# A change to a kernel

A Trainium2 kernel in Tile for eight cores. Each change is traced through the code before it is run; then its result is given, and at the end why.

## The inputs

From the reference program:

~~~python
kernel_name = 'mk_seq_preln_d1_jaxref_r8_8e1583'
~~~

The reference program's inputs, by name, type and shape, before any split over the cores:

~~~text
L0_attn_x: bfloat16 [16, 256, 128]
L0_attn_Wq: bfloat16 [128, 128]
L0_attn_bq: bfloat16 [128]
L0_attn_Wk: bfloat16 [128, 128]
L0_attn_bk: bfloat16 [128]
L0_attn_Wv: bfloat16 [128, 128]
L0_attn_bv: bfloat16 [128]
L0_attn_Wo: bfloat16 [128, 128]
L0_attn_bo: bfloat16 [128]
L0_ffn_Wg: bfloat16 [128, 8]
L0_ffn_Ws1: bfloat16 [128, 256]
L0_ffn_Ws3: bfloat16 [128, 256]
L0_ffn_Ws2: bfloat16 [256, 128]
L0_ffn_We1: bfloat16 [8, 128, 256]
L0_ffn_We3: bfloat16 [8, 128, 256]
L0_ffn_We2: bfloat16 [8, 256, 128]
~~~

## The kernel

This version passes the check below.

~~~python
import numpy as np
from concourse import mybir
BF = mybir.dt.bfloat16
HF = mybir.dt.float16
F32 = mybir.dt.float32
ACT = mybir.ActivationFunctionType
OP = mybir.AluOpType
ET = mybir.EngineType
AX = mybir.AxisListType
H, DH, S, D, FF, E = 16, 8, 256, 128, 256, 8
SCALE = 1.0 / float(np.sqrt(DH))
def input_shard_spec():
    return {"L0_attn_x": (("core_a", "core_b", "hbm"), None, None)}
def _constants():
    p = np.arange(128)
    t = np.arange(2)
    pos = np.concatenate([(2 * p[None, :] + t[:, None]).reshape(-1), np.arange(S)]).astype(np.float32)
    inv = (1.0 / 10000.0 ** (np.arange(0, DH, 2, dtype=np.float32) / DH)).astype(np.float32)
    pair = (p % 8) // 2
    freq = np.where(pair % 2 == 0, inv[0], inv[2]).astype(np.float32)
    ang = freq[:, None] * pos[None, :]
    sign = np.where(p % 2 == 0, -1.0, 1.0).astype(np.float32)
    mask = np.zeros((128, 4), np.float32)
    mask[p, (p % 32) // 8] = 1.0
    cs = [np.cos(ang), np.sin(ang) * sign[:, None]]
    return np.concatenate([np.eye(128, dtype=np.float32), mask] + [c[:, S * s:S * s + S] for s in range(2) for c in cs],
                          axis=1).astype(np.float16)
def kernel(tc, ins, outs):
    nc = tc.nc
    V, A, G, T, SP = nc.vector, nc.scalar, nc.gpsimd, nc.tensor, nc.sync
    x = ins["L0_attn_x"]
    out = outs[0]
    cb_d = nc.inline_tensor(_constants(), name="cb_tab")
    with tc.sbuf_pool(name="const", bufs=1) as cp, tc.sbuf_pool(name="work", bufs=2) as wp, \
            tc.psum_pool(name="pM", bufs=2) as pM, tc.psum_pool(name="pA", bufs=1) as pA:
        order_ = tc.manual_schedule(engines={ET.PE, ET.Activation, ET.DVE, ET.Pool, ET.SP})
        order_.__enter__()
        xs = cp.tile([128, 2, 2, 128], BF, name="xs")
        cb = cp.tile([128, 132], HF, name="cb")
        rope = [cp.tile([128, 2, 256], HF, name="rope%d" % s) for s in range(2)]
        W = {n: cp.tile([128, 128], BF, name="W" + n) for n in "qkvo"}
        brow = cp.tile([128, 4, 128], BF, name="brow")
        Wg = cp.tile([128, 8], BF, name="Wg")
        W1 = cp.tile([128, 9, 256], BF, name="W1")
        W3 = cp.tile([128, 9, 256], BF, name="W3")
        W2 = cp.tile([128, 9, 2, 128], BF, name="W2")
        W3s = cp.tile([128, 256], HF, name="W3s")
        def ldx(s):
            SP.dma_start(out=xs[:, s], in_=x[s, :, :].rearrange(("(p t) d -> p t d", "(t p) d -> p t d")[s], t=2))
        def ldw(n):
            SP.dma_start(out=W[n][:], in_=ins["L0_attn_W" + n][:, :])
        ldx(0)
        SP.dma_start(out=cb[:], in_=cb_d[:, 0:132])
        ldw("k")
        ldw("q")
        SP.dma_start(out=rope[0][:].rearrange("p a b -> p (a b)"), in_=cb_d[:, 132:644])
        ldw("v")
        ldx(1)
        ident = cb[:, 0:128]
        warm = cp.tile([128, 128], BF, name="warm")
        tiny = cp.tile([128, 4], F32, name="tiny")
        eps = cp.tile([128, 1], F32, name="eps")
        ones = cp.tile([128, 256], HF, name="ones")
        mhalf = cp.tile([128, 2], F32, name="mhalf")
        va = cp.tile([128, 2, 2, 16, 9], HF, name="va")
        mask = cp.tile([128, 4, 256], HF, name="mask")
        Wsw = {n: cp.tile([128, 128], BF, name="Wsw" + n) for n in "kq"}
        bsw = cp.tile([128, 2, 128], BF, name="bsw")
        G.memset(brow[:, 0:2], 0.0)
        V.memset(brow[:, 2:4], 0.0)
        for i, n in enumerate("kq"):
            G.dma_start(out=brow[0:1, i], in_=ins["L0_attn_b" + n][:].unsqueeze(0))
        SP.dma_start(out=brow[0:1, 2], in_=ins["L0_attn_bv"][:].unsqueeze(0))
        ldw("o")
        SP.dma_start(out=brow[0:1, 3], in_=ins["L0_attn_bo"][:].unsqueeze(0))
        SP.dma_start(out=rope[1][:].rearrange("p a b -> p (a b)"), in_=cb_d[:, 644:1156])
        SP.dma_start(out=Wg[:], in_=ins["L0_ffn_Wg"][:, :])
        SP.dma_start(out=W1[:, 8], in_=ins["L0_ffn_Ws1"][:, :])
        SP.dma_start(out=W3[:, 8], in_=ins["L0_ffn_Ws3"][:, :])
        SP.dma_start(out=W2[:, 8], in_=ins["L0_ffn_Ws2"][:, :].rearrange("(p c) d -> p c d", c=2))
        SP.dma_start(out=W1[:, 0:8], in_=ins["L0_ffn_We1"][:, :, :].rearrange("e d f -> d e f"))
        SP.dma_start(out=W3[:, 0:8], in_=ins["L0_ffn_We3"][:, :, :].rearrange("e d f -> d e f"))
        SP.dma_start(out=W2[:, 0:8], in_=ins["L0_ffn_We2"][:, :, :].rearrange("e (p c) d -> p e c d", c=2))
        V.memset(warm[:], 0.0)
        V.memset(tiny[:], 1.0)
        V.memset(eps[:], 1e-5)
        V.memset(bsw[:], 0.0)
        V.memset(ones[:], 1.0)
        V.memset(mhalf[:], -0.5)
        V.memset(va[:, :, :, :, 8], 1.0)
        A.activation(tiny[:, 2:3], tiny[:, 0:1], ACT.Sqrt)
        def swap_w(n, eng):
            d2 = Wsw[n][:].rearrange("p (a b) -> p a b", b=2)
            s2 = W[n][:].rearrange("p (a b) -> p a b", b=2)
            for b in range(2):
                eng.tensor_copy(d2[:, :, b], s2[:, :, 1 - b])
        bd = bsw[0:1].rearrange("p i (a b) -> p i a b", b=2)
        bs = brow[0:1, 0:2].rearrange("p i (a b) -> p i a b", b=2)
        for b in range(2):
            G.tensor_copy(bd[:, :, :, b], bs[:, :, :, 1 - b])
        swap_w("k", G)
        G.tensor_copy(mask[:], cb[:, 128:132].unsqueeze(2).to_broadcast([128, 4, 256]))
        def pm(name="pm"):
            return pM.tile([128, 512], F32, name="pm")
        warm4 = warm[:].unsqueeze(1).to_broadcast([128, 4, 128])
        gt = [cp.tile([128, 2, 16], F32, name="gt%d" % s) for s in range(2)]
        rp = [cp.tile([128, 2, 8], F32, name="rp%d" % s) for s in range(2)]
        def warmup(n):
            wps = pm()
            for _ in range(n):
                T.matmul(wps[:], warm[:], warm4, start=True, stop=True)
        warmup(6)
        acc = [pA.tile([128, 512], F32, name="acc%d" % s) for s in range(2)]
        xn = [cp.tile([128, 2, 128], HF, name="xn%d" % s) for s in range(2)]
        xnT = [cp.tile([128, 256], HF, name="xnT%d" % s) for s in range(2)]
        rot = {n: [cp.tile([128, 256], HF, name="rot%s%d" % (n, s)) for s in range(2)] for n in "kq"}
        qz = [cp.tile([128, 16, 256], HF, name="qz%d" % s) for s in range(2)]
        V.memset(qz[0][:, 0:4], 0.0)
        st2 = {}
        mv1 = [cp.tile([128, 2, 2], F32, name="mv1%d" % s) for s in range(2)]
        rs1 = [cp.tile([128, 2], F32, name="rs1%d" % s) for s in range(2)]
        def stats1(s):
            mv, rs = mv1[s], rs1[s]
            st = wp.tile([128, 2, 6], F32, name="st1")
            for t in range(2):
                V.bn_stats(st[:, t], xs[:, s, t])
            if s == 1:
                st2["st1"] = st
                return
            for t in range(2):
                V.bn_aggr(mv[:, t], st[:, t])
            if s == 0:
                sd = wp.tile([128, 2], F32, name="sd")
                A.activation(sd[:], mv[:, :, 1], ACT.Sqrt, bias=eps[:])
                A.activation(tiny[:, 3:4], tiny[:, 0:1], ACT.Exp)
                V.reciprocal(rs[:], sd[:])
        def aggr1(t):
            V.bn_aggr(mv1[1][:, t], st2["st1"][:, t])
        def rstd1():
            ve = wp.tile([128, 2], F32, name="ve")
            V.tensor_scalar(ve[:], mv1[1][:, :, 1], 1e-5, None, OP.add)
            G.tensor_tensor(rs1[1][:], ve[:], mhalf[:], OP.pow)
        def norm1(s):
            for t in range(2):
                V.tensor_scalar(xn[s][:, t], xs[:, s, t], mv1[s][:, t, 0:1], rs1[s][:, t:t + 1], OP.subtract, OP.mult)
        def trans(src, dst, eng=None):
            p = pm()
            pb = p[:].bitcast(HF)
            for t in range(2):
                T.transpose(pb[:, t * 128:(t + 1) * 128], src(t), ident)
            if eng is A:
                A.copy(dst[:], pb[:, 0:256])
            else:
                V.tensor_copy(dst[:], pb[:, 0:256])
        def xT(s):
            trans(lambda t: xn[s][:, t], xnT[s])
        pp = {}
        def proj_b(n):
            i = "kq".index(n)
            p = pp[n, 0] = acc[1 - i]
            T.matmul(p[:, 0:256], brow[:, i], ones[:], start=True, stop=False, skip_group_check=True)
        def proj_s(n):
            T.matmul(pp[n, 0][:, 256:512], bsw[:, "kq".index(n)], ones[:], start=False, stop=False,
                     skip_group_check=True)
        def proj_w(n, s):
            if s:
                pp[n, s] = pm()
            p = pp[n, s]
            T.matmul(p[:, 0:256], W[n][:], xnT[s][:], start=bool(s), stop=True, skip_group_check=True)
            T.matmul(p[:, 256:512], Wsw[n][:], xnT[s][:], start=False, stop=True, skip_group_check=True)
        bcol = cp.tile([128, 4], F32, name="bcol")
        bvc = cp.tile([128, 1], BF, name="bvc")
        bo2 = cp.tile([128, 128], HF, name="bo2")
        G.memset(bo2[:], 0.0)
        def bias_cols():
            p = pm()
            rows = [brow[:, 0], bsw[:, 0], brow[:, 1], bsw[:, 1], brow[:, 2]]
            for j, r in enumerate(rows):
                T.matmul(p[:, j:j + 1], r, ones[:, 0:1], start=(j == 0), stop=True, skip_group_check=True)
            V.tensor_copy(bcol[:], p[:, 0:4])
            V.tensor_copy(bvc[:], p[:, 4:5])
        def bias_out():
            p = pm()
            T.matmul(p[0:1, 0:128], bvc[:], W["o"][:], start=True, stop=False, skip_group_check=True)
            T.matmul(p[0:1, 0:128], ones[:, 0:1], brow[:, 3], start=False, stop=True, skip_group_check=True)
            V.tensor_copy(bo2[0:1], p[0:1, 0:128])
        rr = {}
        kc = cp.tile([128, 512], HF, name="kc")
        qc = cp.tile([128, 256], HF, name="qc")
        rr["q", 0] = cp.tile([128, 2, 256], HF, name="rq")
        def ropem(n, s, a, b):
            if (n, s) not in rr:
                rr[n, s] = wp.tile([128, 2, 256], HF, name="r")
            r = rr[n, s]
            if s:
                for h in range(2):
                    V.scalar_tensor_tensor(r[:, h, a:b], pp[n, s][:, 256 * h + a:256 * h + b],
                                           bcol[:, 2 * "kq".index(n) + h:2 * "kq".index(n) + h + 1],
                                           rope[s][:, h, a:b], OP.add, OP.mult)
                return
            pv_ = kc[:].rearrange("p (h c) -> p h c", h=2)
            V.tensor_tensor(r[:, :, a:b], pv_[:, :, a:b], rope[s][:, :, a:b], OP.mult)
        def ropea(n, s, a, b):
            r = rr[n, s]
            V.tensor_tensor(rot[n][s][:, a:b], r[:, 0, a:b], r[:, 1, a:b], OP.add)
        def qgroup(s, g, a=0, n=4, eng=None):
            r = slice(32 * g, 32 * g + 32)
            (eng or V).tensor_tensor(qz[s][r, 4 * g + a:4 * g + a + n],
                                     rot["q"][s][r].unsqueeze(1).to_broadcast([32, n, 256]), mask[r, a:a + n], OP.mult)
        def vproj(s, eng=None):
            p = pm()
            for t in range(2):
                o = p[:, t * 128:(t + 1) * 128]
                T.matmul(o, xnT[s][:, t * 128:(t + 1) * 128], W["v"][:], start=(t == 0), stop=True,
                         skip_group_check=True)
            (A.copy if eng is A else V.tensor_copy)(
                va[:, s, :, :, 0:8], p[:, 0:256].rearrange("p (t h e) -> p t h e", t=2, h=16))
        oT = [cp.tile([128, 256], HF, name="oT%d" % s) for s in range(2)]
        xn2T = [cp.tile([128, 256], HF, name="xn2T%d" % s) for s in range(2)]
        xw = [cp.tile([128, 8, 256], BF, name="xw%d" % s) for s in range(2)]
        o_ = [cp.tile([128, 2, 16, 8], HF, name="o%d" % s) for s in range(2)]
        xn2 = [cp.tile([128, 2, 128], HF, name="xn2%d" % s) for s in range(2)]
        w = [cp.tile([128, 2, 8], HF, name="w%d" % s) for s in range(2)]
        wT = [cp.tile([16, 128], HF, name="wT%d" % s) for s in range(2)]
        wd = [nc.dram_tensor("wd%d" % s, [16, 128], HF) for s in range(2)]
        wB = [cp.tile([128, 2, 8, 128], HF, name="wB%d" % s) for s in range(2)]
        outsb = cp.tile([128, 2, 2, 128], BF, name="outsb")
        ob0 = cp.tile([128, 258], BF, name="ob0")
        V.memset(ob0[:, 256:258], 1.0)
        every = [cp.tile([128, 8, n], BF, name="every%d" % i) for i, n in enumerate((258, 256))]
        pv = [acc[s][:, 0:288].rearrange("p (t h e) -> p t h e", t=2, h=16) for s in range(2)]
        rcs = [cp.tile([128, 2, 16], F32, name="rc%d" % s) for s in range(2)]
        okc = cp.tile([128, 2, 32], HF, name="okc")
        flag = cp.tile([1, 1], mybir.dt.int32, name="flag")
        def m_rec(s, src=None):
            V.reciprocal(rcs[s][:], (pv[s] if src is None else src)[:, :, :, 8])
        def m_check(s):
            rc = rcs[s][:].rearrange("p t h -> p (t h)")
            lo = wp.tile([128, 32], F32, name="lo")
            G.tensor_scalar(lo[:], rc, 1e18, None, OP.is_le)
            hi = wp.tile([128, 32], F32, name="hi")
            G.tensor_scalar(hi[:], rc, 1e-30, None, OP.is_ge)
            G.tensor_tensor(okc[:, s], lo[:], hi[:], OP.mult)
        okm = cp.tile([128, 1], HF, name="okm")
        def m_ok():
            V.tensor_reduce(okm[:], okc[:].rearrange("p s c -> p (s c)"), AX.X, OP.min)
        def m_ok2():
            p = pm()
            T.matmul(p[:, 0:1], ones[:, 0:128], okm[:], start=True, stop=True)
            V.tensor_scalar(ob0[:, 256:257], p[:, 0:1], 127.5, None, OP.is_ge)
        def m_flag():
            mn = wp.tile([1, 1], F32, name="mn")
            V.tensor_reduce(mn[:], every[0][0:1, :, 256], AX.X, OP.min)
            V.tensor_scalar(flag[:], mn[:], 0.5, None, OP.is_lt)
        def m_norm(s, src=None):
            rc = rcs[s]
            V.tensor_tensor(o_[s][:], (pv[s] if src is None else src)[:, :, :, 0:8], rc[:].unsqueeze(3).to_broadcast([128, 2, 16, 8]),
                            OP.mult)
        def m_oT(s, eng=None):
            trans(lambda t: o_[s][:, t].rearrange("p h e -> p (h e)"), oT[s], eng)
        y_ = {}
        def m_res():
            if "all" not in y_:
                y_["all"] = pA.tile([128, 2, 2, 128], F32, name="acc0")
            for s in range(2):
                y_[s] = y_["all"][:, s]
                for t in range(2):
                    T.matmul(y_[s][:, t], ident, xs[:, s, t], start=(s + t == 0), stop=False, skip_group_check=True)
                    T.matmul(y_[s][:, t], ones[:, 0:128], bo2[:], start=False, stop=False, skip_group_check=True)
        def m_wo(s):
            for t in range(2):
                T.matmul(y_[s][:, t], oT[s][:, t * 128:(t + 1) * 128], W["o"][:], start=False, stop=True,
                         skip_group_check=True)
        def m_stats(s, pool=True):
            p = y_[s].rearrange("p t d -> p (t d)")
            mv = wp.tile([128, 2, 2], F32, name="mv2")
            st = wp.tile([128, 2, 6], F32, name="st2")
            for t in range(2):
                V.bn_stats(st[:, t], p[:, t * 128:(t + 1) * 128])
            for t in range(2):
                V.bn_aggr(mv[:, t], st[:, t])
            ve = wp.tile([128, 2], F32, name="ve")
            (G if s and pool else V).tensor_scalar(ve[:], mv[:, :, 1], 1e-5, None, OP.add)
            rs = wp.tile([128, 2], F32, name="rs2")
            if pool:
                G.tensor_tensor(rs[:], ve[:], mhalf[:], OP.pow)
            else:
                sd = wp.tile([128, 2], F32, name="sd2")
                A.activation(sd[:], ve[:], ACT.Sqrt)
                V.reciprocal(rs[:], sd[:])
            st2["mv", s] = (mv, rs)
        def m_xn2(s):
            p = y_[s].rearrange("p t d -> p (t d)")
            mv, rs = st2["mv", s]
            if s == 1:
                nm = wp.tile([128, 2], F32, name="nm")
                V.scalar_tensor_tensor(nm[:], mv[:, :, 0], -1.0, rs[:], OP.mult, OP.mult)
                for t in range(2):
                    A.activation(xn2[s][:, t], p[:, t * 128:(t + 1) * 128], ACT.Identity, bias=nm[:, t:t + 1],
                                 scale=rs[:, t:t + 1])
                return
            for t in range(2):
                V.tensor_scalar(xn2[s][:, t], p[:, t * 128:(t + 1) * 128], mv[:, t, 0:1], rs[:, t:t + 1],
                                OP.subtract, OP.mult)
        def m_x2T(s, eng=None):
            trans(lambda t: xn2[s][:, t], xn2T[s], eng)
        nz = cp.tile([128, 8], BF, name="nz")
        G.memset(nz[:], 1e-20 / 128)
        def m_gate(s):
            pg = pm()
            for t in range(2):
                o = pg[:, t * 8:(t + 1) * 8]
                T.matmul(o, xn2T[s][:, t * 128:(t + 1) * 128], Wg[:], start=(t == 0), stop=(s == 0),
                         skip_group_check=True)
                if s == 1:
                    T.matmul(o, ones[:, 0:128], nz[:], start=False, stop=True, skip_group_check=True)
            st2["g", s] = pg
        def m_top2(s):
            m_top2a(s)
            m_top2b(s)
            m_top2c(s)
        def m_top2a(s):
            pg = st2["g", s]
            g8 = gt[s][:, :, 0:8]
            if s == 0:
                eg = wp.tile([128, 16], F32, name="eg")
                A.activation(eg[:], pg[:, 0:16], ACT.Exp, scale=-1.0)
                e1 = wp.tile([128, 16], F32, name="e1")
                V.tensor_scalar(e1[:], eg[:], 1.0, None, OP.add)
                V.reciprocal(g8, e1[:].rearrange("p (t e) -> p t e", t=2))
            else:
                sg = wp.tile([128, 16], F32, name="sg")
                A.activation(sg[:], pg[:, 0:16], ACT.Silu)
                rx = wp.tile([128, 16], F32, name="rx")
                V.reciprocal(rx[:], pg[:, 0:16])
                st2["x", s] = (sg, rx)
        def m_top2b(s):
            g8 = gt[s][:, :, 0:8]
            if s == 1:
                sg, rx = st2["x", s]
                V.tensor_tensor(g8, sg[:].rearrange("p (t e) -> p t e", t=2),
                                rx[:].rearrange("p (t e) -> p t e", t=2), OP.mult)
            m8 = wp.tile([128, 2, 8], F32, name="m8")
            for t in range(2):
                V.max(m8[:, t], gt[s][:, t, 0:8])
            st2["m", s] = m8
        def m_top2c(s):
            g8 = gt[s][:, :, 0:8]
            m8 = st2["m", s]
            V.tensor_copy(rp[s][:, :, 0:2], m8[:, :, 0:2])
            den = wp.tile([128, 2], F32, name="den")
            V.tensor_tensor(den[:], m8[:, :, 0], m8[:, :, 1], OP.add)
            rd = wp.tile([128, 2], F32, name="rd")
            V.reciprocal(rd[:], den[:])
            rep = wp.tile([128, 2, 16], F32, name="rep")
            for t in range(2):
                V.match_replace(rep[:, t], rp[s][:, t], gt[s][:, t], 0.0)
            df = wp.tile([128, 2, 8], F32, name="df")
            V.tensor_tensor(df[:], g8, rep[:, :, 0:8], OP.subtract)
            V.scalar_tensor_tensor(w[s][:], df[:], 1.0 / 3.0, rd[:].unsqueeze(2).to_broadcast([128, 2, 8]),
                                   OP.mult, OP.mult)
        def m_wT(s):
            p = pm()
            pb = p[:].bitcast(HF)
            T.transpose(pb[0:16, 0:128], w[s][:].rearrange("p t e -> p (t e)"), ident)
            V.tensor_copy(wT[s][:], pb[0:16, 0:128])
            SP.dma_start(out=wd[s][:, :], in_=wT[s][:])
            for t in (0, 1) if s == 0 else (1,):
                SP.dma_start(out=wB[s][:, t, 4:8].rearrange("p e n -> p (e n)"),
                             in_=wd[s][8 * t + 4:8 * t + 8, :].flatten().unsqueeze(0).to_broadcast([128, 512]))
        def x_pool(s, e0, e1, eng, ts=(0, 1)):
            for t in ts:
                eng.tensor_tensor(xw[s][:, e0:e1, t * 128:(t + 1) * 128], wB[s][:, t, e0:e1],
                                  xn2T[s][:, t * 128:(t + 1) * 128].unsqueeze(1).to_broadcast([128, e1 - e0, 128]),
                                  OP.mult)
        def m_xw(s, ep):
            pw = (pM if ep == 0 else pA).tile([128, 2, 256], F32, name="pm" if ep == 0 else "acc1")
            for ei in range(2):
                for t in range(2):
                    e = 2 * ep + ei
                    T.matmul(pw[:, ei, t * 128:(t + 1) * 128], w[s][:, t, e:e + 1].to_broadcast([128, 128]),
                             ident, start=True, stop=True, skip_group_check=True)
            V.tensor_tensor(xw[s][:, 2 * ep:2 * ep + 2], pw[:],
                            xn2T[s][:].unsqueeze(1).to_broadcast([128, 2, 256]), OP.mult)
        def m_xq(s, t, e0):
            pw = (pM if e0 == 0 else pA).tile([128, 4, 128], F32, name="pm" if e0 == 0 else "acc1")
            for ei in range(4):
                T.matmul(pw[:, ei], w[s][:, t, e0 + ei:e0 + ei + 1].to_broadcast([128, 128]), ident,
                         start=True, stop=True, skip_group_check=True)
            n = slice(t * 128, (t + 1) * 128)
            V.tensor_tensor(xw[s][:, e0:e0 + 4, n], pw[:], xn2T[s][:, n].unsqueeze(1).to_broadcast([128, 4, 128]),
                            OP.mult)
        stats1(0)
        norm1(0)
        proj_b("k")
        proj_b("q")
        warmup(1)
        xT(0)
        swap_w("q", V)
        G.memset(qz[0][:, 4:8], 0.0)
        stats1(1)
        G.memset(qz[0][:, 8:12], 0.0)
        proj_s("k")
        qsw = pm()
        T.matmul(qsw[:, 0:256], bsw[:, 1], ones[:], start=True, stop=False, skip_group_check=True)
        T.matmul(pp["q", 0][:, 0:256], W["q"][:], xnT[0][:], start=False, stop=True, skip_group_check=True)
        T.matmul(qsw[:, 0:256], Wsw["q"][:], xnT[0][:], start=False, stop=True, skip_group_check=True)
        proj_w("k", 0)
        A.copy(qc[:], qsw[:, 0:256])
        for a in (0, 128):
            A.copy(kc[:].rearrange("p (h c) -> p h c", h=2)[:, :, a:a + 128],
                   pp["k", 0][:].rearrange("p (h c) -> p h c", h=2)[:, :, a:a + 128])
        V.tensor_tensor(rr["q", 0][:, 0], pp["q", 0][:, 0:256], rope[0][:, 0], OP.mult)
        aggr1(0)
        V.tensor_tensor(rr["q", 0][:, 1], qc[:], rope[0][:, 1], OP.mult)
        ropea("q", 0, 0, 256)
        ropem("k", 0, 0, 128)
        ropea("k", 0, 0, 128)
        qgroup(0, 0, 0, 2)
        aggr1(1)
        rstd1()
        G.memset(qz[0][:, 12:16], 0.0)
        for g in range(4):
            G.memset(qz[1][:, 4 * g:4 * g + 4], 0.0)
        for s in range(2):
            for i in range(8):
                G.memset(gt[s][:, :, 8 + i:9 + i], -1.0 - i)
                if i < 6:
                    G.memset(rp[s][:, :, 2 + i:3 + i], -1.0 - i)
        G.tensor_scalar(W3s[:], W3[:, 8], 1.0 / 3.0, 0.0, OP.mult, OP.add)
        qgroup(0, 0, 2, 2)
        ropem("k", 0, 128, 256)
        ropea("k", 0, 128, 256)
        qgroup(0, 1)
        norm1(1)
        qgroup(0, 2)
        vproj(0, A)
        warmup(5)
        units = [(s, kt, list(range(4 * g, 4 * g + 4))) for s in range(2) for g in range(4) for kt in range(2)]
        with tc.psum_pool(name="pS", bufs=1) as pS:
            ps_ = {}
            wide = (5, 6, 13, 15)
            pe_ = {}
            def score(i, a):
                s, kt, hs = units[i]
                b = (2 * i + a) % 4
                if i not in wide:
                    ps_[i, a] = pS.tile([128, 2, 256], F32, name="ps%d" % b, offset=2048 * b)[:]
                elif a == 0:
                    pair = pS.tile([128, 2, 2, 256], F32, name="pw%d" % b, offset=2048 * b)
                    ps_[i, 0], ps_[i, 1], ps_[i, 2] = pair[:, 0], pair[:, 1], pair[:]
                h = hs[2 * a]
                T.matmul(ps_[i, a], rot["k"][s][:, kt * 128:(kt + 1) * 128], qz[s][:, h:h + 2], start=True, stop=True)
            def expo(i, a):
                if a == 0:
                    pe_[i] = wp.tile([128, 4, 256], BF, name="pe", bufs=3)
                if i not in wide:
                    A.activation(pe_[i][:, 2 * a:2 * a + 2], ps_[i, a], ACT.Exp, scale=SCALE)
                elif a == 1:
                    A.activation(pe_[i][:].rearrange("p (b h) q -> p b h q", h=2), ps_[i, 2], ACT.Exp, scale=SCALE)
            def pvmm(i):
                s, kt, hs = units[i]
                for a, h in enumerate(hs):
                    for qt in range(2):
                        T.matmul(pv[s][:, qt, h], pe_[i][:, a, qt * 128:(qt + 1) * 128],
                                 va[:, s, kt, h], start=(i % 8 == 0 and a + qt == 0),
                                 stop=(kt == 1), skip_group_check=True)
            between_exp = {14: [lambda: m_top2a(0)]}
            between_score = {7: [lambda: pvmm(7)], 13: [lambda: m_gate(0)]}
            after_score = {
                8: [lambda: m_oT(0)],
                9: [lambda: m_wo(0), lambda: m_stats(0)],
                12: [lambda: m_x2T(0)],
            }
            extra = {
                0: [lambda: xT(1), bias_cols, lambda: qgroup(0, 3)],
                1: [lambda: proj_w("k", 1), lambda: ropem("k", 1, 0, 256), lambda: ropea("k", 1, 0, 256)],
                2: [lambda: proj_w("q", 1), lambda: ropem("q", 1, 0, 256), lambda: ropea("q", 1, 0, 256)],
                3: [lambda: vproj(1), lambda: qgroup(1, 0), lambda: qgroup(1, 2, eng=G)],
                4: [bias_out, lambda: qgroup(1, 1)],
                7: [lambda: m_rec(0), lambda: m_norm(0)],
                8: [m_res, lambda: qgroup(1, 3)],
                9: [lambda: m_check(0)],
                10: [lambda: m_xn2(0)],
                14: [lambda: m_top2b(0), lambda: m_top2c(0), lambda: warmup(2)],
            }
            def run(fs):
                for f in fs or ():
                    f()
            for a in range(2):
                score(0, a)
            for a in range(2):
                score(1, a)
            for i in range(16):
                expo(i, 0)
                run(between_exp.get(i))
                expo(i, 1)
                if i + 2 < 16:
                    score(i + 2, 0)
                run(between_score.get(i))
                if i + 2 < 16:
                    score(i + 2, 1)
                run(after_score.get(i))
                if i != 7:
                    pvmm(i)
                run(extra.get(i))
        A.activation(tiny[:, 2:3], tiny[:, 0:1], ACT.Silu)
        order = [(0, 0, 256, (e,)) for e in (8, 0, 1, 2, 3, 4, 5, 6, 7)]
        order += [(1, 0, 256, (8,))]
        for t in range(2):
            order += [(1, t * 128, 128, es) for es in ((0, 1), (2, 3), (4, 5), (6, 7))]
        NU = len(order)
        h1_, h3_, h_, hs_ = {}, {}, {}, {}
        with tc.psum_pool(name="pH", bufs=2) as pH:
            def fill(i, Wt, src, p):
                s, n0, nt, es = order[i]
                v = p[:, 0:len(es) * 2 * nt].rearrange("p (e c n) -> p e c n", e=len(es), c=2)
                for ei, e in enumerate(es):
                    for c in range(2):
                        wt = W3s[:] if e == 8 and Wt is W3 else Wt[:, e]
                        T.matmul(v[:, ei, c], wt.rearrange("p (m c) -> p c m", c=2)[:, c],
                                 src(s, e)[:, n0:n0 + nt], start=True, stop=True, skip_group_check=True)
            def fill1(i):
                if i not in h1_:
                    h1_[i] = pH.tile([128, 512], F32, name="h1")
                fill(i, W1, lambda s, e: xn2T[s], h1_[i])
            def fill3(i):
                if i not in h3_:
                    h3_[i] = pm() if i in (16, 17) else pH.tile([128, 512], F32, name="h3")
                fill(i, W3, lambda s, e: xn2T[s] if e == 8 else xw[s][:, e], h3_[i])
            sl_ = {}
            def silu(i):
                s, n0, nt, es = order[i]
                n = len(es) * 2 * nt
                sl_[i] = []
                parts = 2 if i == NU - 1 else 1
                for j in range(parts):
                    c = slice(j * n // parts, (j + 1) * n // parts)
                    sl = wp.tile([128, 512], BF, name="sl", bufs=6)
                    A.activation(sl[:, c], h1_[i][:, c], ACT.Silu)
                    sl_[i].append((c, sl))
            def act(i, copy=True):
                s, n0, nt, es = order[i]
                n = len(es) * 2 * nt
                if i not in sl_:
                    silu(i)
                if i not in hs_:
                    hs_[i] = wp.tile([128, 512], BF, name="h", bufs=5)
                h = hs_[i]
                src = h3_[i]
                if copy and i in (1, 5, 6, 8, 9, 10, 11, 12, 13, 14):
                    src = wp.tile([128, 512], BF, name="h3c", bufs=3)
                    A.copy(src[:, 0:n], h3_[i][:, 0:n])
                for c, sl in sl_[i]:
                    V.tensor_tensor(h[:, c], src[:, c], sl[:, c], OP.mult)
                h_[i] = h[:, 0:n].rearrange("p (e c n) -> p e c n", e=len(es), c=2)
            def ymm(i):
                s, n0, nt, es = order[i]
                for t in range(nt // 128):
                    tt = n0 // 128 + t
                    for ei, e in enumerate(es):
                        for c in range(2):
                            T.matmul(y_[s][:, tt], h_[i][:, ei, c, t * 128:(t + 1) * 128], W2[:, e, c],
                                     start=False, stop=(e == 7 and c == 1), skip_group_check=True)
            late = []
            def send(k):
                s, t0, nt = ((0, 0, 2), (1, 0, 1), (1, 1, 1))[k]
                ob = ob0[:] if k == 0 else outsb[:, 1, t0]
                last = A.copy(ob[:, 0:128 * nt].rearrange("p (t d) -> p t d", t=nt), y_[s][:, t0:t0 + nt])
                dst = every[0][:] if k == 0 else every[1][64 * t0:64 * t0 + 64]
                pat = "R p f -> S p R f" if k == 0 else "R (q u) f -> S q R (u f)"
                with tc.collective(replica_groups=[list(range(8))], shared_outs=[dst], sems=1) as cc:
                    (recv,) = cc.sems
                    inc = cc.remote_dma_broadcast_einops(dst, ob, remote_sem=recv, repeat=pat, sizes=None if k == 0 else {"u": 2})
                    cc.wait_inc(recv, inc, acquire=[dst])
                o = out[:, :, :].rearrange("(r s) (p t) d -> s p r (t d)", s=2, t=2)[s]
                if k:
                    o = o[64 * t0:64 * t0 + 64]
                late.append((o, dst[:, :, 0:256]))
                if k != 1:
                    for o, src in late:
                        st = SP.dma_start(out=o, in_=src)
                        if k == 2:
                            tc.add_manual_dep(
                                st.ins, last.ins.name,
                                mybir.DependencyInfo(mybir.DependencyClass.Sync, mybir.DependencyReason.DATA),
                                reason="stores follow the last broadcast")
                    late.clear()
            hb = {
                0: [lambda: m_stats(1)],
                1: [lambda: m_xw(0, 1), lambda: m_xn2(1), lambda: m_x2T(1, A), lambda: m_gate(1)],
                4: [lambda: m_top2a(1), lambda: m_top2b(1)],
                5: [lambda: m_top2c(1), m_ok],
                6: [m_ok2],
                8: [lambda: m_xq(1, 0, 0)],
                9: [lambda: send(0), lambda: m_xq(1, 0, 4)],
                10: [lambda: m_xq(1, 1, 0)],
                11: [lambda: m_xq(1, 1, 4)],
                14: [lambda: send(1)],
            }
            fill1(0)
            silu(0)
            m_rec(1)
            m_norm(1)
            m_wT(0)
            m_xw(0, 0)
            fill3(0)
            m_oT(1, A)
            fill1(1)
            fill3(1)
            m_wo(1)
            order_.__exit__(None, None, None)
            order_ = tc.manual_schedule(engines={ET.Pool, ET.SP, ET.DVE})
            order_.__enter__()
            def pool_early():
                m_check(1)
                x_pool(0, 4, 6, G)
                x_pool(0, 6, 8, G)
            hb[1].append(pool_early)
            def safe_attention():
                for s in range(2):
                    acc_ = pm()
                    pvx = acc_[:, 0:288].rearrange("p (t h e) -> p t h e", t=2, h=16)
                    for h in range(16):
                        for qt in range(2):
                            p = pm()
                            T.matmul(p[:, 0:256], qz[s][:, h, qt * 128:(qt + 1) * 128], rot["k"][s][:],
                                     start=True, stop=True, skip_group_check=True)
                            mx = wp.tile([128, 1], F32, name="mx")
                            V.tensor_reduce(mx[:], p[:, 0:256], AX.X, OP.max)
                            nx = wp.tile([128, 1], F32, name="nx")
                            V.tensor_scalar(nx[:], mx[:], -SCALE, None, OP.mult)
                            pr = wp.tile([128, 256], HF, name="pr")
                            A.activation(pr[:], p[:, 0:256], ACT.Exp, scale=SCALE, bias=nx[:])
                            pb = p[:, 256:512].bitcast(HF)
                            for kt in range(2):
                                T.transpose(pb[:, kt * 128:(kt + 1) * 128], pr[:, kt * 128:(kt + 1) * 128], ident)
                            pt = wp.tile([128, 256], HF, name="pt")
                            V.tensor_copy(pt[:], pb[:, 0:256])
                            for kt in range(2):
                                T.matmul(pvx[:, qt, h], pt[:, kt * 128:(kt + 1) * 128], va[:, s, kt, h],
                                         start=(h + qt + kt == 0), stop=(kt == 1), skip_group_check=True)
                    m_rec(s, pvx)
                    m_norm(s, pvx)
                    m_oT(s)
            def redo():
                warmup(60)
                safe_attention()
                m_res()
                for s in range(2):
                    m_wo(s)
                for s in range(2):
                    m_stats(s, pool=False)
                    m_xn2(s)
                    m_x2T(s)
                    m_gate(s)
                    m_top2(s)
                    for ep in range(4):
                        m_xw(s, ep)
                for d in (h1_, h3_, hs_, sl_):
                    d.clear()
                for i in range(NU):
                    fill1(i)
                    fill3(i)
                    act(i, copy=False)
                    ymm(i)
                again = cp.tile([128, 8, 512], BF, name="again")
                V.tensor_copy(outsb[:], y_["all"][:])
                with tc.collective(replica_groups=[list(range(8))], shared_outs=[again[:]], sems=1) as cc:
                    (recv,) = cc.sems
                    inc = cc.remote_dma_broadcast_einops(
                        again[:], outsb[:].rearrange("p s t d -> p (s t d)"), remote_sem=recv,
                        repeat="R p f -> S p R f")
                    cc.wait_inc(recv, inc, acquire=[again[:]])
                o = out[:, :, :].rearrange("(r s) (p t) d -> s p r (t d)", s=2, t=2)[0]
                SP.dma_start(out=o, in_=again[:, :, 0:256])
                for t in range(2):
                    o = out[:, :, :].rearrange("(r s) (t p) d -> s t p r d", s=2, t=2)[1, t]
                    SP.dma_start(out=o, in_=again[:, :, 256 + 128 * t:384 + 128 * t])
            for i in range(NU):
                act(i)
                if i > 0 and i != NU - 3:
                    ymm(i - 1)
                if i + 2 < NU:
                    fill1(i + 2)
                if i == NU - 3:
                    ymm(i - 1)
                for f in hb.get(i, ()):
                    f()
                if i + 2 < NU:
                    fill3(i + 2)
            ymm(NU - 1)
            send(2)
            m_flag()
            rv = nc.values_load(flag[:], min_val=0, max_val=1)
            with tc.If(rv > 0):
                redo()
        order_.__exit__(None, None, None)
~~~

## The check

Each version is built for the chip and then run in the instruction-level simulator with its race detector on. The run must end, and the outputs must be finite and agree with the reference within bounds. A version can fail by a data race, a semaphore race, a deadlock, NaN or inf, wrong values, a read of memory that it has not written, or a refusal by the build. The simulator fills memory that was never written with NaN and refuses most reads of bytes that still belong to an earlier tile. Tile gives a tile its slot at its first write; tiles of one tag take their slots in the order in which the code first writes them, while other ready work may be reordered; a deadlock over slots is found when the kernel is built.

## Change 1, to the kernel above

~~~diff
--- before.py
+++ after.py
@@ -413,12 +413,12 @@
         V.tensor_tensor(rr["q", 0][:, 0], pp["q", 0][:, 0:256], rope[0][:, 0], OP.mult)
         aggr1(0)
         V.tensor_tensor(rr["q", 0][:, 1], qc[:], rope[0][:, 1], OP.mult)
+        aggr1(1)
         ropea("q", 0, 0, 256)
         ropem("k", 0, 0, 128)
+        rstd1()
         ropea("k", 0, 0, 128)
         qgroup(0, 0, 0, 2)
-        aggr1(1)
-        rstd1()
         G.memset(qz[0][:, 12:16], 0.0)
         for g in range(4):
             G.memset(qz[1][:, 4 * g:4 * g + 4], 0.0)
@@ -439,7 +439,7 @@
         units = [(s, kt, list(range(4 * g, 4 * g + 4))) for s in range(2) for g in range(4) for kt in range(2)]
         with tc.psum_pool(name="pS", bufs=1) as pS:
             ps_ = {}
-            wide = (5, 6, 13, 15)
+            wide = (3, 5, 6, 13, 14, 15)
             pe_ = {}
             def score(i, a):
                 s, kt, hs = units[i]
@@ -465,7 +465,7 @@
                         T.matmul(pv[s][:, qt, h], pe_[i][:, a, qt * 128:(qt + 1) * 128],
                                  va[:, s, kt, h], start=(i % 8 == 0 and a + qt == 0),
                                  stop=(kt == 1), skip_group_check=True)
-            between_exp = {14: [lambda: m_top2a(0)]}
+            before_exp = {15: [lambda: m_top2(0)]}
             between_score = {7: [lambda: pvmm(7)], 13: [lambda: m_gate(0)]}
             after_score = {
                 8: [lambda: m_oT(0)],
@@ -482,7 +482,7 @@
                 8: [m_res, lambda: qgroup(1, 3)],
                 9: [lambda: m_check(0)],
                 10: [lambda: m_xn2(0)],
-                14: [lambda: m_top2b(0), lambda: m_top2c(0), lambda: warmup(2)],
+                14: [lambda: warmup(2)],
             }
             def run(fs):
                 for f in fs or ():
@@ -492,8 +492,8 @@
             for a in range(2):
                 score(1, a)
             for i in range(16):
+                run(before_exp.get(i))
                 expo(i, 0)
-                run(between_exp.get(i))
                 expo(i, 1)
                 if i + 2 < 16:
                     score(i + 2, 0)
~~~

### Trace

1. The diff, hunk by hunk.
 - Hunk 1 moves `aggr1(1)` ahead of `ropea("q", 0, 0, 256)` and `rstd1()` ahead of `ropea("k", 0, 0, 128)`. Touched: `mv1[1]`, the kept `st1` tile, `ve`, `rs1[1]`.
 - Hunk 2 adds units 3 and 14 to `wide`. Touched: tags `pw2` and `pw0` of pS, two banks each.
 - Hunk 3 replaces `between_exp` by `before_exp = {15: [m_top2(0)]}`.
 - Hunk 4 leaves only `warmup(2)` in `extra[14]`.
 - Hunk 5 runs `before_exp` ahead of `expo(i, 0)` and drops the `between_exp` call.

2. Hunk 1, data. `aggr1(1)` reads `st2["st1"][:, 1]`, written by `V.bn_stats` in `stats1(1)`, traced earlier. `rstd1` reads `mv1[1][:, :, 1]`, both halves of which now come from `aggr1(0)` and `aggr1(1)`, each above it. `mhalf` is set by `V.memset` near the start. Every byte has its writer first.

3. Hunk 1, queues. Could DVE and Pool wait on each other? No Pool instruction lies between the old and new places, so Pool still runs memset `qz[0][:, 8:12]`, pow, memset `12:16`. The pow waits for DVE's `ve`, now earlier on DVE. DVE's next need of the pow is `norm1(1)`, further down. The Pool memsets ahead of the pow wait on nothing that DVE does later. There is no cycle.

4. Hunk 2, banks. `b = (2*i + a) % 4`; the pair is made at a=0. Unit 3: 6%4=2, `pw2`, bytes 4096 to 8191, banks 2 and 3. Unit 14: 28%4=0, `pw0`, banks 0 and 1. Units 5, 13 and 15 are `pw2`, unit 6 is `pw0`. No pair begins at an odd bank or runs past 8192 bytes.

5. Hunk 2, holders. Does the pair meet bytes still in use? Unit 3 is scored in trip 1, after `expo(1, 0)` and `expo(1, 1)` are issued; these read `ps2` and `ps3` of unit 1. Tile orders the overwrite after those reads, and both precede it in the text. Unit 5 takes `pw2` again in trip 3, after `expo(3, 1)`. Unit 14 is scored in trip 12, after both halves of `expo(12)` read `ps0`, `ps1`. Unit 15 takes `pw2` in trip 13, after `expo(13, 1)`. In each case the reader needs only scores and, once all three `pe` slots are taken, the end of an earlier `pvmm`, all already on PE's queue, so no circular wait forms.

6. Hunk 2, the exponentials. For a wide unit `expo(i, 0)` only makes the `pe` tile, and `expo(i, 1)` writes all 4x256 from `ps_[i, 2]`, shaped [128,2,2,256], through the view `p b h q`. The two score matmuls fill `pair[:, 0]` and `pair[:, 1]`, one bank each, 512 fp32. Scores for units 3 and 14 precede their exp by two trips. The Trainium skill's advanced-details page says one instruction may read several PSUM banks. `pvmm(3)` and `pvmm(14)` follow the full write.

7. After the loop pH reuses pS's banks. Unit 14's `pw0` is last read by `expo(14, 1)`, unit 15's `pw2` by `expo(15, 1)`; `fill1(0)` comes later in PE's order.

8. Hunks 3 to 5, pM slots. First writes now run: `m_x2T(0)` in trip 12, `m_gate(0)` in trip 13, `warmup(2)` in trip 14, then `m_wT(0)`. With two slots, can `warmup` stall on `pg`, whose reader now comes after it? It needs the slot of `m_x2T(0)`, released by the DVE copy issued in trip 12. `pg` keeps the other slot until ACT's `eg` Exp, placed ahead of `expo(15, 1)`. `m_wT(0)` claims that slot after the loop. The suspicion closes on the two-slot count.

9. `m_top2(0)` itself. Its parts run a, b, c, so `st2["m", 0]` is set before c reads it. `gt[0]` columns 8 to 15 and `rp[0]` columns 2 to 7 come from the Pool memsets before the loop. `w[0]` is written in trip 15, before `m_wT(0)` and `m_xw(0, 0)`. The ACT Exp waits only for trip 13's gate matmuls. PE meanwhile has `score(15, 1)`, `pvmm(13)`, `pvmm(14)` and the warm-up, none needing `w[0]`.

10. Names: `between_exp` had one use, removed; `before_exp` stands outside `run` and before the loop. The redo path's `m_top2` is unchanged.

11. Weighing: no step yields a fault. The riskiest new access is unit 14's pair over banks 0 and 1; `expo(12, 1)`, issued ahead of `score(14, 0)`, closes it. The forecast is a pass.

Verdict before the run: it passes the check (chance of passing: 93 in 100).

### Result

The version passed the check.

## Why change 1 passed

A near version read memory that it had not written, or went out of bounds:

~~~text
concourse.bass_interp.WorkerFailure: Worker process crashed during simulation: 1 (exit code 1), 2 (exit code 1), 3 (exit code 1), 4 (exit code 1), 5 (exit code 1), 6 (exit code 1), 7 (exit code 1), 8 (exit code 1)
Worker 1 raised RuntimeError: Attempt to read data for sbuf tensor gt0_167 (id: 30) accessed memory that's uninitialized
(The other workers' errors are in this exception's `raised`, and on stderr.)
~~~

From that version to this one:

~~~diff
--- before.py
+++ after.py
@@ -466,5 +466,5 @@
                                  va[:, s, kt, h], start=(i % 8 == 0 and a + qt == 0),
                                  stop=(kt == 1), skip_group_check=True)
-            before_exp = {15: [lambda: m_top2a(0)]}
+            before_exp = {15: [lambda: m_top2(0)]}
             between_score = {7: [lambda: pvmm(7)], 13: [lambda: m_gate(0)]}
             after_score = {
@@ -483,5 +483,5 @@
                 9: [lambda: m_check(0)],
                 10: [lambda: m_xn2(0)],
-                14: [lambda: m_top2b(0), lambda: m_top2c(0), lambda: warmup(2)],
+                14: [lambda: warmup(2)],
             }
             def run(fs):
~~~

The place that could most easily have broken is the new position of the router's top-2 work. `m_top2a(0)` moved from trip 14 to the head of trip 15, and it alone writes `gt[0][:, :, 0:8]`, through `V.reciprocal(g8, ...)`. `m_top2b(0)` reads those columns in `V.max(m8[:, t], gt[s][:, t, 0:8])`; for s == 0 it writes no part of `gt` itself.

`before_exp = {15: [lambda: m_top2(0)]}` keeps this right, because `m_top2` calls a, b and c in that order, and `extra[14]` holds only `warmup(2)`.

The near version put only `m_top2a(0)` at trip 15 and left `m_top2b(0)` and `m_top2c(0)` in `extra[14]`, one trip earlier. Columns 0 to 7 had then no writer before `V.max`, since the Pool memsets fill only columns 8 to 15. The message names `gt0_167` as uninitialized; the first reader is likely that `V.max`, though the message names no instruction. The rule comes from the code and the message: code order fixes which write a read can see, and a read traced before the only write has nothing to wait for.

The new wide pairs hold too: unit 14 takes `pw0` over banks 0 and 1 after `expo(12, 1)`, and unit 3 takes `pw2` over banks 2 and 3 after `expo(1, 1)`.

The trace in hindsight. Step 9 decided it: parts run a, b, c, and `w[0]` is ready before `m_wT(0)`. It named the Pool fills of columns 8 to 15 but did not spell out that `V.reciprocal` in `m_top2a` writes columns 0 to 7, the very bytes the near run found unwritten. The recount agrees: units 3, 5, 13 and 15 start at bank 2, units 6 and 14 at bank 0, and the two pM slots go to `m_x2T(0)`, `m_gate(0)`, `warmup(2)` and `m_wT(0)` in turn. The pass settles the slot doubt of step 8 and the queue doubt of step 3 for the build and the simulator; a chip run is not run.

To carry over. When a stage split into parts is moved between trips of an unrolled schedule, check that every part reading a tile still comes in the code after the part that first writes those columns; fills of neighbouring columns do not count.
